# Extra PE keep-warm matmuls in the Gram, output-projection and inverse-apply phases of the delta layer

A Trainium2 kernel in raw Bass, reviewed for correctness before it was run.

## The reference

~~~python
import numpy as np
import jax
import jax.numpy as jnp
def _softmax(x, axis=-1):
    return jax.nn.softmax(x, axis=axis)
def _gelu(x):
    return jax.nn.gelu(x, approximate=True)
def _silu(x):
    return jax.nn.silu(x)
def _sigmoid(x):
    return jax.nn.sigmoid(x)
def _layernorm(x, axis=-1, eps=1e-05):
    m = jnp.mean(x, axis=axis, keepdims=True)
    v = jnp.var(x, axis=axis, keepdims=True)
    return (x - m) / jnp.sqrt(v + eps)
def _scatter_add(tgt, idx, src, axis=0):
    return tgt.at[idx].add(src)
def _segment_sum(src, seg, n):
    return jax.ops.segment_sum(src, seg, n)
kernel_name = 'mk_metaformer_d2_conv_nchw768_r4_e2e7c2'
def setup_inputs(seed: int=0):
    np.random.seed(seed)
    _w = jnp.asarray
    def _rec_inputs():
        import jax
        import jax.numpy as jnp
        _gk = jax.random.key(seed)
        x = -4.65e-05 + 0.9999 * jax.random.normal(jax.random.fold_in(_gk, 1), (16, 192, 16, 16), jnp.float32)
        return x
    x = _rec_inputs()
    def _L0_conv_setup():
        import jax, jax.numpy as jnp
        import numpy as np
        B, C_IN, C_OUT, H, W = (16, 192, 192, 16, 16)
        G = 16
        key = jax.random.key(seed)
        k1, k2 = jax.random.split(key)
        x = jax.random.normal(k1, (B, C_IN, H, W), dtype=jnp.float32)
        bound = float(np.sqrt(6.0 / (C_IN + C_OUT)))
        Wg = jax.random.uniform(k2, (G, C_OUT, C_IN), dtype=jnp.float32, minval=-bound, maxval=bound)
        bg = jnp.zeros((G, C_OUT), dtype=jnp.float32)
        return {'x': x, 'Wg': Wg, 'bg': bg}
    _L0_conv_all = _L0_conv_setup()
    _L0_conv_in = {k: v for k, v in _L0_conv_all.items() if k in ('Wg', 'bg')}
    del _L0_conv_all
    def _L0_ffn_setup():
        import jax, jax.numpy as jnp
        import numpy as np
        NUM_EXPERTS = 8
        TOP_K = 2
        INIT_STD = 0.02
        key = jax.random.key(seed)
        k = jax.random.split(key, 6)
        B, S, D, F, E = (2, 512, 192, 768, NUM_EXPERTS)
        hidden_states = jax.random.normal(k[0], (B, S, D), dtype=jnp.float32)
        gate_w = jax.random.normal(k[1], (D, E), dtype=jnp.float32) * (1.0 / np.sqrt(D))
        w_up = jax.random.normal(k[2], (E, D, F), dtype=jnp.float32) * INIT_STD
        b_up = jnp.zeros((E, F), dtype=jnp.float32)
        w_down = jax.random.normal(k[3], (E, F, D), dtype=jnp.float32) * INIT_STD
        b_down = jnp.zeros((E, D), dtype=jnp.float32)
        return {'hidden_states': hidden_states, 'gate_w': gate_w, 'w_up': w_up, 'b_up': b_up, 'w_down': w_down, 'b_down': b_down}
    _L0_ffn_all = _L0_ffn_setup()
    _L0_ffn_in = {k: v for k, v in _L0_ffn_all.items() if k in ('gate_w', 'w_up', 'b_up', 'w_down', 'b_down')}
    del _L0_ffn_all
    def _L1_conv_setup():
        import jax, jax.numpy as jnp
        import numpy as np
        CHUNK = 16
        def l2norm(x, eps=1e-06):
            return x * jax.lax.rsqrt(jnp.sum(x * x, axis=-1, keepdims=True) + eps)
        def delta_rule_chunked(q, k, v, beta):
            B, H, L, D = q.shape
            n = L // CHUNK
            def to_chunks(t):
                return jnp.moveaxis(t.reshape(B, H, n, CHUNK, *(t.shape[4:] if t.ndim > 4 else ())) if False else t.reshape(B, H, n, CHUNK, -1) if t.ndim == 4 else t.reshape(B, H, n, CHUNK), 2, 0)
            qc = jnp.moveaxis(q.reshape(B, H, n, CHUNK, D), 2, 0)
            kc = jnp.moveaxis(k.reshape(B, H, n, CHUNK, D), 2, 0)
            vc = jnp.moveaxis(v.reshape(B, H, n, CHUNK, D), 2, 0)
            bc = jnp.moveaxis(beta.reshape(B, H, n, CHUNK), 2, 0)
            strict = jnp.tril(jnp.ones((CHUNK, CHUNK), bool), -1)
            incl = jnp.tril(jnp.ones((CHUNK, CHUNK), bool))
            eye = jnp.eye(CHUNK, dtype=q.dtype)
            def step(S, inp):
                qi, ki, vi, bi = inp
                kk = jnp.einsum('bhid,bhjd->bhij', ki, ki)
                T = eye + jnp.where(strict, bi[..., :, None] * kk, 0.0)
                rhs = bi[..., None] * (vi - jnp.einsum('bhcd,bhde->bhce', ki, S))
                U = jax.scipy.linalg.solve_triangular(T, rhs, lower=True)
                qk = jnp.einsum('bhid,bhjd->bhij', qi, ki)
                O = jnp.einsum('bhcd,bhde->bhce', qi, S) + jnp.einsum('bhij,bhje->bhie', jnp.where(incl, qk, 0.0), U)
                S_new = S + jnp.einsum('bhcd,bhce->bhde', ki, U)
                return (S_new, O)
            S0 = jnp.zeros((B, H, D, D), q.dtype)
            _, O = jax.lax.scan(step, S0, (qc, kc, vc, bc))
            return jnp.moveaxis(O, 0, 2).reshape(B, H, L, D)
        key = jax.random.key(seed)
        ks = jax.random.split(key, 7)
        B, C, Hh, Ww = (8, 192, 16, 16)
        n_heads = 12
        s = 1.0 / np.sqrt(C)
        x = jax.random.normal(ks[0], (B, C, Hh, Ww), jnp.float32)
        Wq = jax.random.normal(ks[1], (C, C), jnp.float32) * s
        Wk = jax.random.normal(ks[2], (C, C), jnp.float32) * s
        Wv = jax.random.normal(ks[3], (C, C), jnp.float32) * s
        Wb = jax.random.normal(ks[4], (C, n_heads), jnp.float32) * s
        Wo = jax.random.normal(ks[5], (C, C), jnp.float32) * s
        return {'x': x, 'Wq': Wq, 'Wk': Wk, 'Wv': Wv, 'Wb': Wb, 'Wo': Wo}
    _L1_conv_all = _L1_conv_setup()
    _L1_conv_in = {k: v for k, v in _L1_conv_all.items() if k in ('Wq', 'Wk', 'Wv', 'Wb', 'Wo')}
    del _L1_conv_all
    def _L1_ffn_setup():
        import jax, jax.numpy as jnp
        import numpy as np
        TOP_K = 2
        key = jax.random.key(seed)
        ks = jax.random.split(key, 5)
        B, T, C, H, E = (4, 256, 192, 768, 8)
        x = jax.random.normal(ks[0], (B, T, C), dtype=jnp.float32)
        Wg = jax.random.normal(ks[1], (C, E), dtype=jnp.float32) * 0.02
        W1 = jax.random.normal(ks[2], (E, C, H), dtype=jnp.float32) * (1.0 / np.sqrt(C))
        b1 = jnp.zeros((E, H), dtype=jnp.float32)
        W2 = jax.random.normal(ks[3], (E, H, C), dtype=jnp.float32) * (1.0 / np.sqrt(H))
        b2 = jnp.zeros((E, C), dtype=jnp.float32)
        return {'x': x, 'Wg': Wg, 'W1': W1, 'b1': b1, 'W2': W2, 'b2': b2}
    _L1_ffn_all = _L1_ffn_setup()
    _L1_ffn_in = {k: v for k, v in _L1_ffn_all.items() if k in ('Wg', 'W1', 'b1', 'W2', 'b2')}
    del _L1_ffn_all
    return {'x': x, 'L0_conv_Wg': _L0_conv_in['Wg'], 'L0_conv_bg': _L0_conv_in['bg'], 'L0_ffn_gate_w': _L0_ffn_in['gate_w'], 'L0_ffn_w_up': _L0_ffn_in['w_up'], 'L0_ffn_b_up': _L0_ffn_in['b_up'], 'L0_ffn_w_down': _L0_ffn_in['w_down'], 'L0_ffn_b_down': _L0_ffn_in['b_down'], 'L1_conv_Wq': _L1_conv_in['Wq'], 'L1_conv_Wk': _L1_conv_in['Wk'], 'L1_conv_Wv': _L1_conv_in['Wv'], 'L1_conv_Wb': _L1_conv_in['Wb'], 'L1_conv_Wo': _L1_conv_in['Wo'], 'L1_ffn_Wg': _L1_ffn_in['Wg'], 'L1_ffn_W1': _L1_ffn_in['W1'], 'L1_ffn_b1': _L1_ffn_in['b1'], 'L1_ffn_W2': _L1_ffn_in['W2'], 'L1_ffn_b2': _L1_ffn_in['b2']}
def reference(x, L0_conv_Wg, L0_conv_bg, L0_ffn_gate_w, L0_ffn_w_up, L0_ffn_b_up, L0_ffn_w_down, L0_ffn_b_down, L1_conv_Wq, L1_conv_Wk, L1_conv_Wv, L1_conv_Wb, L1_conv_Wo, L1_ffn_Wg, L1_ffn_W1, L1_ffn_b1, L1_ffn_W2, L1_ffn_b2):
    import jax
    import jax.numpy as jnp
    def _L0_conv_ref(x, Wg, bg):
        import jax, jax.numpy as jnp
        import numpy as np
        B, C_IN, C_OUT, H, W = (16, 192, 192, 16, 16)
        G = 16
        Bb, C, Hh, Ww = x.shape
        H4, W4 = (Hh // 4, Ww // 4)
        xg = x.reshape(Bb, C, H4, 4, W4, 4).transpose(0, 2, 4, 3, 5, 1)
        xg = xg.reshape(Bb, H4, W4, 16, C)
        y = jnp.einsum('bhwgc,goc->bhwgo', xg, Wg) + bg
        O = y.shape[-1]
        y = y.reshape(Bb, H4, W4, 4, 4, O).transpose(0, 5, 1, 3, 2, 4)
        out = y.reshape(Bb, O, Hh, Ww)
        return out
    def _L0_ffn_ref(hidden_states, gate_w, w_up, b_up, w_down, b_down):
        import jax, jax.numpy as jnp
        import numpy as np
        NUM_EXPERTS = 8
        TOP_K = 2
        INIT_STD = 0.02
        B, S, D = hidden_states.shape
        E = gate_w.shape[1]
        x = hidden_states.reshape(-1, D)
        T = x.shape[0]
        logits = x @ gate_w
        probs = jax.nn.softmax(logits, axis=-1)
        top_w, top_i = jax.lax.top_k(probs, TOP_K)
        combine = jnp.zeros((T, E), dtype=x.dtype).at[jnp.arange(T)[:, None], top_i].add(top_w)
        h = jax.nn.gelu(jnp.einsum('td,edf->tef', x, w_up) + b_up, approximate=False)
        y = jnp.einsum('tef,efd->ted', h, w_down) + b_down[None, :, :]
        out = jnp.einsum('ted,te->td', y, combine)
        return out.reshape(B, S, D)
    def _L1_conv_ref(x, Wq, Wk, Wv, Wb, Wo):
        import jax, jax.numpy as jnp
        import numpy as np
        CHUNK = 16
        def l2norm(x, eps=1e-06):
            return x * jax.lax.rsqrt(jnp.sum(x * x, axis=-1, keepdims=True) + eps)
        def delta_rule_chunked(q, k, v, beta):
            B, H, L, D = q.shape
            n = L // CHUNK
            def to_chunks(t):
                return jnp.moveaxis(t.reshape(B, H, n, CHUNK, *(t.shape[4:] if t.ndim > 4 else ())) if False else t.reshape(B, H, n, CHUNK, -1) if t.ndim == 4 else t.reshape(B, H, n, CHUNK), 2, 0)
            qc = jnp.moveaxis(q.reshape(B, H, n, CHUNK, D), 2, 0)
            kc = jnp.moveaxis(k.reshape(B, H, n, CHUNK, D), 2, 0)
            vc = jnp.moveaxis(v.reshape(B, H, n, CHUNK, D), 2, 0)
            bc = jnp.moveaxis(beta.reshape(B, H, n, CHUNK), 2, 0)
            strict = jnp.tril(jnp.ones((CHUNK, CHUNK), bool), -1)
            incl = jnp.tril(jnp.ones((CHUNK, CHUNK), bool))
            eye = jnp.eye(CHUNK, dtype=q.dtype)
            def step(S, inp):
                qi, ki, vi, bi = inp
                kk = jnp.einsum('bhid,bhjd->bhij', ki, ki)
                T = eye + jnp.where(strict, bi[..., :, None] * kk, 0.0)
                rhs = bi[..., None] * (vi - jnp.einsum('bhcd,bhde->bhce', ki, S))
                U = jax.scipy.linalg.solve_triangular(T, rhs, lower=True)
                qk = jnp.einsum('bhid,bhjd->bhij', qi, ki)
                O = jnp.einsum('bhcd,bhde->bhce', qi, S) + jnp.einsum('bhij,bhje->bhie', jnp.where(incl, qk, 0.0), U)
                S_new = S + jnp.einsum('bhcd,bhce->bhde', ki, U)
                return (S_new, O)
            S0 = jnp.zeros((B, H, D, D), q.dtype)
            _, O = jax.lax.scan(step, S0, (qc, kc, vc, bc))
            return jnp.moveaxis(O, 0, 2).reshape(B, H, L, D)
        B, C, Hh, Ww = x.shape
        L = Hh * Ww
        n_heads = Wb.shape[1]
        D = C // n_heads
        t = x.reshape(B, C, L).transpose(0, 2, 1)
        def heads(z):
            return z.reshape(B, L, n_heads, D).transpose(0, 2, 1, 3)
        q = l2norm(heads(jax.nn.silu(t @ Wq)))
        k = l2norm(heads(jax.nn.silu(t @ Wk)))
        v = heads(jax.nn.silu(t @ Wv))
        beta = jax.nn.sigmoid(t @ Wb).transpose(0, 2, 1)
        o = delta_rule_chunked(q, k, v, beta)
        o = o.transpose(0, 2, 1, 3).reshape(B, L, C)
        y = o @ Wo
        out = t + y
        return out.transpose(0, 2, 1).reshape(B, C, Hh, Ww)
    def _L1_ffn_ref(x, Wg, W1, b1, W2, b2):
        import jax, jax.numpy as jnp
        import numpy as np
        TOP_K = 2
        E = Wg.shape[-1]
        logits = jnp.einsum('btc,ce->bte', x, Wg)
        probs = jax.nn.softmax(logits, axis=-1)
        top_vals, top_idx = jax.lax.top_k(probs, TOP_K)
        gates = (jax.nn.one_hot(top_idx, E, dtype=probs.dtype) * top_vals[..., None]).sum(-2)
        h = jax.nn.relu(jnp.einsum('btc,ech->bteh', x, W1) + b1)
        y = jnp.einsum('bteh,ehc->btec', h, W2) + b2
        out = jnp.einsum('bte,btec->btc', gates, y)
        return out
    def _gn(v, G=32, eps=1e-05):
        B_, C_, H_, W_ = v.shape
        g = v.reshape(B_, G, C_ // G, H_, W_)
        m = jnp.mean(g, axis=(2, 3, 4), keepdims=True)
        s = jnp.var(g, axis=(2, 3, 4), keepdims=True)
        return ((g - m) / jnp.sqrt(s + eps)).reshape(v.shape)
    def _ln_c(v, eps=1e-06):
        m = jnp.mean(v, axis=1, keepdims=True)
        s = jnp.var(v, axis=1, keepdims=True)
        return (v - m) / jnp.sqrt(s + eps)
    def _ln_t(v, eps=1e-05):
        m = jnp.mean(v, axis=-1, keepdims=True)
        s = jnp.var(v, axis=-1, keepdims=True)
        return (v - m) / jnp.sqrt(s + eps)
    def _to_tokens(v):
        B_, C_, H_, W_ = v.shape
        return v.reshape(B_, C_, H_ * W_).transpose(0, 2, 1)
    def _from_tokens(t, like):
        B_, C_, H_, W_ = like.shape
        return t.transpose(0, 2, 1).reshape(B_, C_, H_, W_)
    x = x + _L0_conv_ref(_ln_c(x), L0_conv_Wg, L0_conv_bg)
    t = _to_tokens(x)
    t = t + _L0_ffn_ref(_ln_t(t), L0_ffn_gate_w, L0_ffn_w_up, L0_ffn_b_up, L0_ffn_w_down, L0_ffn_b_down)
    x = _from_tokens(t, x)
    x = x + _L1_conv_ref(_ln_c(x), L1_conv_Wq, L1_conv_Wk, L1_conv_Wv, L1_conv_Wb, L1_conv_Wo)
    t = _to_tokens(x)
    t = t + _L1_ffn_ref(_ln_t(t), L1_ffn_Wg, L1_ffn_W1, L1_ffn_b1, L1_ffn_W2, L1_ffn_b2)
    x = _from_tokens(t, x)
    return x
_drawn_inputs = setup_inputs
def setup_inputs(seed=0):
    import zlib
    import numpy as np
    out = dict(_drawn_inputs(seed))
    spreads = {'L0_conv_bg': (0.0, 0.1),
     'L0_ffn_b_up': (0.0, 0.706),
     'L0_ffn_b_down': (0.0, 0.1),
     'L1_ffn_b1': (0.0, 0.8),
     'L1_ffn_b2': (0.0, 0.8)}
    factors = {}
    for name, (base, spread) in spreads.items():
        noise = np.random.default_rng([zlib.crc32(name.encode()), seed]).standard_normal(out[name].shape)
        drawn = base * np.exp(spread * noise) if base else spread * noise
        out[name] = jnp.asarray(drawn.astype(out[name].dtype))
    for name, factor in factors.items():
        out[name] = (out[name] * factor).astype(out[name].dtype)
    return out
~~~

## The kernel before

This version passed the check below.

Parts that the change does not touch are left out, as marked.

~~~python
import math
from contextlib import ExitStack
import concourse.bass as bass
from concourse import mybir
F32 = mybir.dt.float32
F32R = mybir.dt.float32r
BF16 = mybir.dt.bfloat16
I32 = mybir.dt.int32
U32 = mybir.dt.uint32
ALU = mybir.AluOpType
ACT = mybir.ActivationFunctionType
AX_X = mybir.AxisListType.X
P = 128
def spread(ap, axis, n):
    wide = ap.unsqueeze(axis)
    shape = list(wide.shape)
    shape[axis] = n
    return wide.broadcast_to(shape)
def repeat(eng, trips, body):
    body(0)
    if trips > 1:
        with eng.Fori(1, trips) as i:
# ... lines 23 to 34 left out
class Order:
# ... lines 36 to 47 left out
    def leave(self, trips):
        self.base, self.k, self.it, self.per = self.base + self.per * trips, 0, 0, 0
def keep_warm(pe, place, ones, times):
    rows, n = place.shape
    wide = spread(ones[:], 1, n // P) if n > P else ones[:, 0:n]
    for _ in range(times):
        pe.matmul(place, ones[:, 0:rows], wide, start=n == 512, stop=True, skip_group_check=True)
def metaformer(nc, x, conv_w, conv_b, moe_args, delta_args, out):
    B, C, H, W = x.shape
    L = H * W
    T = B * L
    NT = T // P
    CK = C // 2
    NG = conv_w.shape[0]
    GS = 4
    E = moe_args[0][0].shape[1]
    FF = moe_args[0][1].shape[2]
    FK = FF // P
    FH = FF // 2
    TAIL = C - P
    SLOT_TILES = 2 * NT + E - 1
    assert SLOT_TILES % 2 == 1
    assert T & (T - 1) == 0 and 2 * NT + 1 <= 256
    AHEAD = 2
    LISTED = SLOT_TILES + AHEAD
    with ExitStack() as top:
        def sb(name, shape, dt=F32, ctx=top):
            return ctx.enter_context(nc.sbuf_tensor(name, shape, dt))
        def ps(name, shape, dt=F32, ctx=top):
            return ctx.enter_context(nc.psum_tensor(name, shape, dt))
        def sem(name):
            return top.enter_context(nc.semaphore(name))
        def dram(name, shape, dt=F32):
            return nc.dram_tensor(name, shape, dt, kind="Internal").ap()
# ... lines 82 to 84 left out
        ident = sb("ident", [P, P])
        ones = sb("ones", [P, P])
        before = sb("before", [P, P])
        mean_w = sb("mean_w", [CK, CK])
# ... lines 89 to 106 left out
        with ExitStack() as c, nc.Block() as block:
            iota_i = sb("iota_i", [P, P], I32, c)
            @block.gpsimd
            def _(pool):
                order = Order(pool, const_pool)
                order.mark(pool.memset(ident[:], 0.0))
                order.mark(pool.memset(before[:], 1.0))
                order.mark(pool.memset(ones[:], 1.0))
                order.mark(pool.memset(zeros[:], 0.0))
                order.mark(pool.memset(mean_w[:], 1.0 / C))
# ... lines 117 to 137 left out
        STATS_MARKS = 2 * GS + 1
# ... lines 139 to 177 left out
        def moe(n, act_fn, w1, w2, b2, ctx, load, next_eps):
            gate_w = moe_args[n][0]
            nm = lambda s: f"{s}{n}"
            Q = 4
            STRIP = P // Q
# ... lines 183 to 188 left out
            GROUPS = NT // Q
            PART = 8
            PARTS = 2 * NT // PART
            with ExitStack() as rc:
# ... lines 193 to 238 left out
                XN_OUT = 32 * (GROUPS // 4)
                with nc.Block() as block:
# ... lines 241 to 256 left out
                    def _(pe):
# ... lines 258 to 286 left out
                        flat = lambda t: t[:].rearrange("p e t -> p (e t)")
                        pe.matmul(psN[:, 0:E], ones[:], upto_t[:, :, NT - 1], start=True, stop=True).then_inc(rank_psum, 1)
                        pe.matmul(psR[:, 0:E * NT], before[:], flat(taken), start=True, stop=False)
                        pe.matmul(psR[:, 0:E * NT], ones[:], flat(before_t), start=False, stop=True).then_inc(rank_psum, 1)
                        for c in range(PARTS):
                            pe.wait_ge(ids_ready, 3 * PART * (c + 1))
# ... lines 293 to 343 left out
                    def _(v):
# ... lines 345 to 384 left out
                        step(v.tensor_copy(tiles[:], tilesi[:]))
                        step(v.tensor_tensor_scan(upto[:], ones[:, 0:E], tiles[:], 0.0, ALU.mult, ALU.add))
                        step(v.tensor_tensor(base[:], upto[:], tiles[:], ALU.subtract))
                        v.wait_ge(rank_psum, 2)
# ... lines 389 to 434 left out
            with ExitStack() as tc:
# ... lines 436 to 451 left out
                TRIPS = SLOT_TILES // 2
                LAST = SLOT_TILES - 1
                with nc.Block() as block:
# ... lines 455 to 530 left out
                    def _(v):
                        v.tensor_copy(xT_tail[TAIL:TAIL + 2, :, :], spread(ones[TAIL:TAIL + 2, :], 1, 2)).then_inc(ones_set, 1)
                        def x_rest(tile, u):
                            v.wait_ge(xT_ready, tile + 1)
# ... lines 535 to 578 left out
            with ExitStack() as gc:
                HALF = NT // 2
# ... lines 581 to 586 left out
                TRIPS = NT // 4
# ... lines 588 to 631 left out
        def delta(ctx):
            wq, wk, wv, wb, wo = delta_args
            NH = wb.shape[1]
            D = C // NH
            K = 16
            HC = NH // 2
            PAIRS = HC // 2
            STRIP = 2 * K
            NS = P // STRIP
            QUADS = B // NS
            QT = NT // QUADS
            UT = QT // 2
            UNITS = 2 * QUADS
            STEPS = 2 * UT
            SYS = UT * NS * 2
            HG = P // SYS
            HS = NH // HG
            FIRST = {2: (1, 4), 3: (4, 6), 4: (6, 7), 5: (7, 8), 6: (8, 9), 7: (9, 10)}
            SPREAD = {0: (1, 4), 1: (4, 6), 2: (6, 7), 3: (7, 8), 4: (8, 9), 5: (9, 10), 6: (10, 11), 7: (11, 12)}
            LATE, LAST = (12, 14), (14, K)
# ... lines 652 to 684 left out
            kk_rows = dram("kk_rows", [UNITS, SYS, K, C])
            x_rows = dram("x_rows", [UNITS, SYS, K, C])
            names = ("d_weights", "d_const", "d_pads", "d_pool", "d_dve", "t_ready", "t_turned", "t_copied", "qk_psum", "v_psum", "qk_act", "v_act",
                     "squares", "gates", "roots", "scaled", "k_subs", "kq_turned", "kq_copied", "gram", "kk_done", "mt_done",
                     "kk_out", "kk_in", "x_done", "x_out", "x_in", "c_psum", "parted", "w_copied", "u_psum", "u_ready", "s_psum", "s_ready",
                     "q_psum", "q_copied", "o_psum", "o_copied_d", "y_psum_d", "y_copied", "y_added", "squared", "summed", "combined", "fetched0", "fetched1")
            S = {s: sem("d_" + s) for s in names}
            halves_of = lambda ap: ap.rearrange("p (b t) -> p b t", t=K)[:, 0:4:3, :]
            def padded(ap):
                return ap.rearrange("p (x b) d -> p x (b d)", b=2).rearrange("p x (b d) -> p x b d", d=D)[:, :, 0:4:3, :]
            def by_pair(ap):
                return ap.rearrange("p (x b d) -> p x b d", b=2, d=D)
            def slot(h, m):
                return (h % 2) * UT + m
            def updates(h, c):
                return (h // 2) * (2 * STEPS - 1) + (h % 2) * STEPS + c
            def in_halves(ap):
                return ap.rearrange("c x (b t) -> c x b t", t=K)[:, :, 0:4:3, :]
            with nc.Block() as block:
                @block.gpsimd
                def _(pool):
                    order = Order(pool, S["d_pool"])
                    order.mark(pool.iota(strip_i[:, 0, :], pattern=[[1, STRIP]], base=0, channel_multiplier=0))
                    order.mark(pool.iota(strip_i[:, 1, :], pattern=[[0, STRIP]], base=0, channel_multiplier=1))
                    order.mark(pool.memset(blocks[:], 1.0))
                    order.wait()
                    order.mark(pool.affine_select(out=blocks[:], in_=blocks[:], compare_op=ALU.is_ge, fill=0.0, base=0,
                                                  pattern=[[-D, HC], [0, D]], channel_multiplier=1))
                    order.wait()
                    pool.affine_select(out=blocks[:], in_=blocks[:], compare_op=ALU.is_ge, fill=0.0, base=D - 1,
                                       pattern=[[D, HC], [0, D]], channel_multiplier=-1).then_inc(S["d_const"], 1)
                    pool.wait_ge(S["d_dve"], 1)
                    order.mark(pool.memset(inv[:], 0.0))
                    for t in (q_T, w_T, u_pad):
                        pool.memset(t[:], 0.0).then_inc(S["d_pads"], 1)
                    order.wait()
                    pool.affine_select(out=inv[:], in_=inv[:], compare_op=ALU.not_equal, fill=1.0, base=0,
                                       pattern=[[1, K], [0, HS], [-1, K]], channel_multiplier=0).then_inc(S["d_pads"], 1)
                @block.sync
                def _(sp):
                    def fetch_pairs(h):
                        if h >= 2:
                            sp.wait_ge(S["combined"], UT * (h - 1))
                        for m in range(UT):
                            sp.dma_start(got[:, h % 2, m, :, :], pair_rows[h * UT + m]).then_inc(S[f"fetched{h % 2}"], 16)
                    fetch_pairs(0)
                    for n, w in enumerate((wq, wk, wv, wb)):
                        sp.dma_start(w_all[:, :, n * C:n * C + w.shape[1]], w.rearrange("(k c) o -> c k o", k=2)).then_inc(S["d_weights"], 16)
                    sp.dma_start(w_o[:], wo.rearrange("(k c) o -> c k o", k=2)).then_inc(S["d_weights"], 16)
                    fetch_pairs(1)
                    for h in range(UNITS):
                        if h + 2 < UNITS:
                            fetch_pairs(h + 2)
                        tokens = lambda rows: rows[h].rearrange("(n g b) s c -> g b s n c", g=NS, b=2)
                        places = [(g, b, STRIP * g + K * b) for g in range(NS) for b in range(2)]
                        at = slice(slot(h, 0), slot(h, 0) + UT)
                        sp.wait_ge(S["kk_done"], 2 * UT * (h + 1))
                        for g, b, p0 in places:
                            sp.dma_start(tokens(kk_rows)[g, b], x_T[p0:p0 + K, at, b, :]).then_inc(S["kk_out"], 16)
                        sp.wait_ge(S["kk_out"], 128 * (h + 1))
                        for f in range(HG):
                            sp.dma_start(kk[SYS * f:SYS * (f + 1), :, :, :].rearrange("p s h t -> p s (h t)"),
                                         kk_rows[h, :, :, f * HS * K:(f + 1) * HS * K]).then_inc(S["kk_in"], 16)
                        sp.wait_ge(S["x_done"], h + 1)
                        for f in range(HG):
                            sp.dma_start(x_rows[h, :, :, f * HS * K:(f + 1) * HS * K],
                                         inv[SYS * f:SYS * (f + 1), :, :, :].rearrange("p s h t -> p s (h t)")).then_inc(S["x_out"], 16)
                        sp.wait_ge(S["x_out"], 16 * HG * (h + 1))
                        for g, b, p0 in places:
                            sp.dma_start(x_T[p0:p0 + K, at, b, :], tokens(x_rows)[g, b]).then_inc(S["x_in"], 16)
                    sp.wait_ge(S["x_in"], 128 * UNITS)
                @block.tensor
                def _(pe):
                    pe.wait_ge(S["d_weights"], 16 * 5)
                    pe.wait_ge(S["d_dve"], 1)
                    keep_warm(pe, bank[:, 7, :], ones, 4)
                    def turn_tokens(h, m):
                        tile, u = h * UT + m, m % 2
                        pe.wait_ge(S["t_ready"], tile + 1)
                        if tile:
                            pe.wait_ge(S["qk_act"], tile)
                        for k in range(2):
                            last = pe.transpose(bank[0:CK, 6, k * P:(k + 1) * P], tn[:, u, k * CK:(k + 1) * CK], ident[:])
                        last.then_inc(S["t_turned"], 1)
                    def project_qk(h, m):
                        tile, u = h * UT + m, m % 2
                        pe.wait_ge(S["t_copied"], tile + 1)
                        for k in range(2):
                            last = pe.matmul(bank[:, 6, 0:2 * C], tT[:, u, k, :], w_all[:, k, 0:2 * C], start=k == 0, stop=k == 1)
                        last.then_inc(S["qk_psum"], 1)
                    def project_v(h, m):
                        tile, u = h * UT + m, m % 2
                        pe.wait_ge(S["t_copied"], tile + 1)
                        if tile:
                            pe.wait_ge(S["v_act"], 2 * tile)
                        for k in range(2):
                            last = pe.matmul(bank[:, 7, 0:C + NH], tT[:, u, k, :], w_all[:, k, 2 * C:3 * C + NH], start=k == 0, stop=k == 1)
                        last.then_inc(S["v_psum"], 1)
                    def tokens_step(h, c):
                        m = c // 2
                        if c % 2 == 0:
                            if m:
                                project_v(h, m - 1)
                            turn_tokens(h, m)
                        else:
                            project_qk(h, m)
                            if m == UT - 1:
                                project_v(h, m)
                    def turn_keys(h, m):
                        tile, b0 = h * UT + m, 4 * (m % 2)
                        if m == 0:
                            pe.wait_ge(S["scaled"], 3 * h + 3)
                        if tile >= 2:
                            pe.wait_ge(S["kq_copied"], 4 * (tile - 1))
                        if h >= 2 and m < 2:
                            pe.wait_ge(S["y_copied"], (h - 2) * UT + 3 + m)
                        if h < 2 and m == 1:
                            pe.wait_ge(S["v_act"], 2 * UT * (h + 1))
                        for x, lo in enumerate((C, C + CK, 0, CK)):
                            last = pe.transpose(bank[0:CK, b0 + 3, x * P:(x + 1) * P], raw[:, slot(h, m), lo:lo + CK], ident[:])
                        last.then_inc(S["kq_turned"], 1)
                    def grams(h, m):
                        tile, u, b0 = h * UT + m, m % 2, 4 * (m % 2)
                        pe.wait_ge(S["kq_copied"], 4 * tile + 4)
                        if tile >= 2:
                            pe.wait_ge(S["mt_done"], tile - 1)
                        for f in range(2):
                            for g in range(NS):
                                for a in range(PAIRS):
                                    rows = slice(STRIP * a, STRIP * (a + 1))
                                    last = pe.matmul(bank[STRIP * g:STRIP * (g + 1), b0 + a, f * P:(f + 1) * P],
                                                     k_T[rows, u, f, STRIP * g:STRIP * (g + 1)], kq_m[rows, u, f * NS + g, :],
                                                     start=True, stop=True, tile_position=(STRIP * a, STRIP * g))
                        last.then_inc(S["gram"], 1)
                    def both(h):
                        turn_keys(h, 0)
                        for m in range(UT):
                            if m + 1 < UT:
                                turn_keys(h, m + 1)
                            grams(h, m)
                    def outputs(h, m):
                        tile, n, b0 = h * UT + m, slot(h, m), 4 * (m % 2)
                        if m == 0:
                            pe.wait_ge(S["u_ready"], STEPS * (h + 1))
                            pe.wait_ge(S["q_copied"], UT * (h + 1))
                            pe.wait_ge(S["s_ready"], updates(h, STEPS - h % 2))
                        if m == 1 and h + 2 < UNITS:
                            pe.wait_ge(S["qk_act"], UT * (h + 3))
                            pe.wait_ge(S["v_act"], 2 * UT * (h + 3))
                        if m >= 2:
                            pe.wait_ge(S["y_copied"], tile - 1)
                        for f in range(2):
                            for g in range(NS):
                                rows = slice(STRIP * g, STRIP * (g + 1))
                                pe.matmul(bank[0:CK, b0 + g, f * STRIP:(f + 1) * STRIP], o_q[rows, n, f * CK:(f + 1) * CK], ident[rows, rows],
                                          start=f == 0, stop=False, skip_group_check=True, tile_position=(STRIP * g, 0))
                        for f in range(2):
                            for b in range(2):
                                for a in range(PAIRS):
                                    for g in range(NS):
                                        rows = slice(STRIP * g, STRIP * (g + 1))
                                        last = pe.matmul(bank[STRIP * a:STRIP * (a + 1), b0 + g, f * STRIP:(f + 1) * STRIP],
                                                         u_pad[rows, n, f * HC + 2 * a + b, :], qk_T[rows, n, 4 * a + 2 * f + b, :],
                                                         start=False, stop=True, skip_group_check=True, tile_position=(STRIP * g, STRIP * a))
                        last.then_inc(S["o_psum"], 1)
                    def back(h, m):
                        tile, u, b0 = h * UT + m, m % 2, 4 * (m % 2)
                        pe.wait_ge(S["o_copied_d"], tile + 1)
                        for f in range(2):
                            last = pe.matmul(bank[:, b0, P:P + C], o_T[:, u, f, :], w_o[:, f, :], start=f == 0, stop=f == 1)
                        last.then_inc(S["y_psum_d"], 1)
                    def out_of(h):
                        outputs(h, 0)
                        for m in range(UT):
                            if m + 1 < UT:
                                outputs(h, m + 1)
                            back(h, m)
                    def apply_inverse(h, m):
                        tile, n, b0 = h * UT + m, slot(h, m), 4 * (m % 2)
                        if m == 0:
                            pe.wait_ge(S["x_in"], 128 * (h + 1))
                            pe.wait_ge(S["scaled"], 3 * h + 3)
                        if m < 2:
                            if h + 1 < UNITS:
                                pe.wait_ge(S["mt_done"], (h + 1) * UT + 3 + m)
                            else:
                                pe.wait_ge(S["y_copied"], (h - 1) * UT + 3 + m)
                        else:
                            pe.wait_ge(S["parted"], 2 * (tile - 1))
                        for x in range(2):
                            for f in range(2):
                                for a in range(PAIRS):
                                    here, at = (1 + x) * C + f * CK + STRIP * a, (2 * x + f) * 2 * STRIP
                                    there = (4 * a + 2 * f) * K
                                    for g in range(NS):
                                        rows = slice(STRIP * g, STRIP * (g + 1))
                                        last = pe.matmul(bank[STRIP * a:STRIP * (a + 1), b0 + g, at:at + 2 * STRIP], raw[rows, n, here:here + STRIP],
                                                         x_T[rows, n, :, there:there + STRIP].rearrange("p s (b t) -> p b s t", b=2),
                                                         start=True, stop=True, skip_group_check=True, tile_position=(STRIP * g, STRIP * a))
                        last.then_inc(S["c_psum"], 1)
                    def scan_step(h, c):
                        n, sub, first = slot(h, c // 2), c % 2, h % 2 == 0 and c == 0
                        tile, done, buf = h * UT + c // 2, updates(h, c), c % 2
                        if c == 0:
                            pe.wait_ge(S["parted"], 2 * UT * (h + 1))
                            pe.wait_ge(S["k_subs"], 2 * UT * (h + 1))
                            keep_warm(pe, bank[:, 7, :], ones, 2)
                        if sub == 0:
                            pe.wait_ge(S["w_copied"], 2 * tile + 2)
                            if h or c:
                                pe.wait_ge(S["u_ready"], h * STEPS + c)
                            for f in range(2):
                                for g in range(NS):
                                    last = pe.matmul(bank[STRIP * g:STRIP * (g + 1), 4, f * CK:(f + 1) * CK], y_T[:, n, f, STRIP * g:STRIP * (g + 1)],
                                                     ident[0:CK, 0:CK], start=f == 0, stop=True, skip_group_check=True, tile_position=(0, STRIP * g))
                        if not first:
                            pe.wait_ge(S["s_ready"], done)
                            for f in range(2):
                                for g in range(NS):
                                    last = pe.matmul(bank[STRIP * g:STRIP * (g + 1), 4, f * CK:(f + 1) * CK],
                                                     w_T[:, n, f * NS + g, STRIP * sub:STRIP * (sub + 1)], state[:, buf, g, f, :],
                                                     start=False, stop=True, skip_group_check=True, tile_position=(0, STRIP * g))
                        last.then_inc(S["u_psum"], 1)
                        if not first:
                            if sub == 0 and tile:
                                pe.wait_ge(S["q_copied"], tile)
                            for f in range(2):
                                for g in range(NS):
                                    last = pe.matmul(bank[STRIP * g:STRIP * (g + 1), 5, f * CK:(f + 1) * CK],
                                                     q_T[:, n, f * NS + g, STRIP * sub:STRIP * (sub + 1)], state[:, buf, g, f, :],
                                                     start=f == 0 and (sub == 0 or h % 2 == 0 and c == 1), stop=sub == 1,
                                                     skip_group_check=True, tile_position=(0, STRIP * g))
                            if sub:
                                last.then_inc(S["q_psum"], 1)
                        if h % 2 and c == 0:
                            for f in range(2):
                                for g in range(NS):
                                    pe.matmul(bank[0:CK, g, f * CK:(f + 1) * CK], ident[0:CK, 0:CK], state[:, buf, g, f, :],
                                              start=f == 0, stop=False, skip_group_check=True)
                        pe.wait_ge(S["u_ready"], h * STEPS + c + 1)
                        if h % 2 == 0 or c < STEPS - 1:
                            for f in range(2):
                                for g in range(NS):
                                    rows = slice(STRIP * g, STRIP * (g + 1))
                                    last = pe.matmul(bank[0:CK, g, f * CK:(f + 1) * CK], k_sub[rows, n, sub, f * CK:(f + 1) * CK],
                                                     padded(u_pad[rows, n, f * HC:(f + 1) * HC, :]), start=f == 0 and first, stop=True,
                                                     skip_group_check=True, tile_position=(STRIP * g, 0))
                            last.then_inc(S["s_psum"], 1)
                            if h + 2 >= UNITS:
                                keep_warm(pe, bank[:, 4, 384:512], ones, 1)
                    for h in range(2):
                        for c in range(STEPS):
                            tokens_step(h, c)
                        both(h)
                    for m in range(UT):
                        apply_inverse(0, m)
                    for h in range(UNITS):
                        for c in range(STEPS):
                            scan_step(h, c)
                            if h + 2 < UNITS:
                                tokens_step(h + 2, c)
                        out_of(h)
                        if h + 2 < UNITS:
                            both(h + 2)
                        if h + 1 < UNITS:
                            for m in range(UT):
                                apply_inverse(h + 1, m)
                @block.scalar
                def _(act):
                    act.wait_ge(S["d_dve"], 1)
                    def copy_tokens(h, m):
                        tile, u = h * UT + m, m % 2
                        act.wait_ge(S["t_turned"], tile + 1)
                        if tile >= 2:
                            act.wait_ge(S["v_psum"], tile - 1)
                        act.activation(tT[:, u, :, :], bank[0:CK, 6, 0:2 * P].rearrange("c (k t) -> c k t", k=2), ACT.Copy).then_inc(S["t_copied"], 1)
                    def silu_qk(h, m):
                        tile = h * UT + m
                        act.wait_ge(S["qk_psum"], tile + 1)
                        if h >= 2 and m == 0:
                            act.wait_ge(S["kq_turned"], UT * (h - 1))
                            act.wait_ge(S["c_psum"], UT * (h - 1))
                            act.wait_ge(S["k_subs"], 2 * UT * (h - 1))
                        act.activation(raw[:, slot(h, m), 0:2 * C], bank[:, 6, 0:2 * C], ACT.Silu).then_inc(S["qk_act"], 1)
                    def square(h, m):
                        tile, u = h * UT + m, m % 2
                        act.wait_ge(S["qk_act"], tile + 1)
                        if tile >= 2:
                            act.wait_ge(S["summed"], tile - 1)
                        act.activation(sq[:, u, :], raw[:, slot(h, m), 0:2 * C], ACT.Square).then_inc(S["squared"], 1)
                    def silu_v(h, m):
                        tile = h * UT + m
                        act.wait_ge(S["v_psum"], tile + 1)
                        if h and m == 0:
                            act.wait_ge(S["scaled"], 3 * h)
                        act.activation(raw[:, slot(h, m), 2 * C:3 * C], bank[:, 7, 0:C], ACT.Silu).then_inc(S["v_act"], 1)
                        act.activation(beta[:, m, :], bank[:, 7, C:C + NH], ACT.Copy).then_inc(S["v_act"], 1)
                    def tokens_step(h, c):
                        m = c // 2
                        if c % 2 == 0:
                            if m:
                                silu_v(h, m - 1)
                            copy_tokens(h, m)
                        else:
                            silu_qk(h, m)
                            square(h, m)
                            if m == UT - 1:
                                silu_v(h, m)
                    def roots(h):
                        act.wait_ge(S["v_act"], 2 * UT * (h + 1))
                        act.activation(beta[:], beta[:], ACT.Sigmoid).then_inc(S["gates"], 1)
                        act.wait_ge(S["gates"], h + 1)
                        act.activation(beta[:], beta[:], ACT.Sqrt).then_inc(S["roots"], 1)
                        act.wait_ge(S["squares"], h + 1)
                        act.activation(ss[:], ss[:], ACT.Sqrt, bias=eps[1e-6][:, 0:1]).then_inc(S["roots"], 1)
                    def copy_keys(h, m):
                        tile, u, n, turned = h * UT + m, m % 2, slot(h, m), bank[0:CK, 4 * (m % 2) + 3, :]
                        act.wait_ge(S["kq_turned"], tile + 1)
                        if tile >= 2:
                            act.wait_ge(S["gram"], tile - 1)
                        act.activation(k_T[:, u, :, :], turned[:, 0:2 * P].rearrange("c (f t) -> c f t", f=2), ACT.Copy).then_inc(S["kq_copied"], 1)
                        kq = turned.rearrange("c (x y t) -> c y x t", x=2, t=STRIP)
                        for b in range(2):
                            act.activation(kq_m[:, u, :, 2 * b * STRIP:2 * (b + 1) * STRIP].rearrange("c y (x t) -> c y x t", x=2), kq,
                                           ACT.Copy, scale=in_sub[0:CK, b:b + 1]).then_inc(S["kq_copied"], 1)
                        if h == 0 and m == 0:
                            act.wait_ge(S["d_pads"], 4)
                        if h >= 2 and m == 0:
                            act.wait_ge(S["q_psum"], UT * (h - 1))
                        act.activation(in_halves(q_T[:, n, :, :]), turned[:, 2 * P:4 * P].rearrange("c (y b t) -> c y b t", b=2, t=K),
                                       ACT.Copy, scale=-1.0).then_inc(S["kq_copied"], 1)
                    def copy_grams(h, m):
                        tile, n, b0 = h * UT + m, slot(h, m), 4 * (m % 2)
                        act.wait_ge(S["gram"], tile + 1)
                        if h >= 2 and m == 0:
                            act.wait_ge(S["c_psum"], UT * (h - 1))
                        for b in range(2):
                            act.activation(x_T[:, n, b, :].rearrange("p (a y t) -> p a y t", a=PAIRS, t=K),
                                           bank[:, b0:b0 + PAIRS, 0:2 * P].rearrange("p a (y k b t) -> p a y k b t", y=4, k=2, b=2)[:, :, :, 0, b, :],
                                           ACT.Copy, scale=not_sub[:, b:b + 1]).then_inc(S["kk_done"], 1)
                    def both(h):
# ... lines 1026 to 1030 left out
                    def copy_outputs(h, m):
                        tile, u, b0 = h * UT + m, m % 2, 4 * (m % 2)
                        act.wait_ge(S["o_psum"], tile + 1)
                        if tile >= 2:
                            act.wait_ge(S["y_psum_d"], tile - 1)
                        act.activation(o_T[:, u, :, :].rearrange("c f (g t) -> c g f t", g=NS),
                                       bank[0:CK, b0:b0 + NS, 0:2 * STRIP].rearrange("c g (f t) -> c g f t", f=2), ACT.Copy).then_inc(S["o_copied_d"], 1)
                    def copy_y(h, m):
                        tile = h * UT + m
# ... lines 1040 to 1057 left out
                    def part_heads(h, m):
                        tile, u, b0 = h * UT + m, m % 2, 4 * (m % 2)
                        act.wait_ge(S["c_psum"], tile + 1)
                        if tile >= 2:
                            act.wait_ge(S["w_copied"], 2 * (tile - 1))
                        for b in range(2):
                            act.activation(parted[:, u, b, :, :, :].rearrange("c y g t -> c g y t"),
                                           bank[0:CK, b0:b0 + NS, 0:8 * STRIP].rearrange("c g (y b t) -> c g y b t", b=2, t=STRIP)[:, :, :, b, :],
                                           ACT.Copy, scale=in_sub[0:CK, b:b + 1]).then_inc(S["parted"], 1)
                    def scan_step(h, c):
# ... lines 1068 to 1105 left out
                def _(v):
# ... lines 1107 to 1172 left out
                    def mask_grams(h, m):
                        tile, n, b0 = h * UT + m, slot(h, m), 4 * (m % 2)
                        v.wait_ge(S["kk_done"], 2 * tile + 2)
                        if h >= 2:
                            v.wait_ge(S["o_psum"], tile - QT + 1)
                        v.tensor_tensor(qk_T[:, n, :, :].rearrange("p (a y) t -> p a y t", a=PAIRS),
                                        bank[:, b0:b0 + PAIRS, 0:2 * P].rearrange("p a (y k t) -> p a y k t", k=2, t=STRIP)[:, :, :, 1, :],
                                        spread(spread(causal[:], 1, 4), 1, PAIRS), ALU.mult).then_inc(S["mt_done"], 1)
                    def add_outputs(h):
# ... lines 1182 to 1300 left out
        with ExitStack() as m0:
# ... lines 1302 to 1304 left out
            with ExitStack() as a:
                xc = sb("xc", [CK, 2, T], ctx=a)
                xn = sb("xn", [CK, 2, T], ctx=a)
                BLK = 512
                NB = T // BLK
                GRP = 4
# ... lines 1311 to 1508 left out
_INS = ['x', 'L0_conv_Wg', 'L0_conv_bg', 'L0_ffn_gate_w', 'L0_ffn_w_up', 'L0_ffn_b_up', 'L0_ffn_w_down', 'L0_ffn_b_down',
        'L1_conv_Wq', 'L1_conv_Wk', 'L1_conv_Wv', 'L1_conv_Wb', 'L1_conv_Wo', 'L1_ffn_Wg', 'L1_ffn_W1', 'L1_ffn_b1',
        'L1_ffn_W2', 'L1_ffn_b2']
_OUTS = [((16, 192, 16, 16), 'float32')]
def kernel(**inputs):
# ... lines 1514 to 1519 left out
    for name in _INS:
        a = _np.ascontiguousarray(inputs[name])
        arrays[f"in_{name}_dram"] = a
        aps[name] = nc.dram_tensor(f"in_{name}_dram", a.shape, _mybir.dt.from_np(a.dtype), kind="ExternalInput").ap()
    (shape, dtype), = _OUTS
    out = nc.dram_tensor("out_0_dram", shape, _mybir.dt.from_np(_np.dtype(dtype)), kind="ExternalOutput").ap()
# ... lines 1526 to 1531 left out
~~~

## The change

The change aims to keep TensorE's clock gate open through parts of the delta layer where PE waits on ScalarE and VectorE. It issues one dummy `ones` matmul per tile after `grams`, after `back` and ahead of the products in `apply_inverse`. Each dummy writes PSUM columns that the phase does not use, without `start`, so no live value should change. No semaphore count is touched.

~~~diff
--- before.py
+++ after.py
@@ -821,8 +821,9 @@
                         for m in range(UT):
                             if m + 1 < UT:
                                 turn_keys(h, m + 1)
                             grams(h, m)
+                            keep_warm(pe, bank[:, 4 * (m % 2) + 2, 384:512], ones, 1)
                     def outputs(h, m):
                         tile, n, b0 = h * UT + m, slot(h, m), 4 * (m % 2)
                         if m == 0:
                             pe.wait_ge(S["u_ready"], STEPS * (h + 1))
@@ -852,8 +853,9 @@
                         pe.wait_ge(S["o_copied_d"], tile + 1)
                         for f in range(2):
                             last = pe.matmul(bank[:, b0, P:P + C], o_T[:, u, f, :], w_o[:, f, :], start=f == 0, stop=f == 1)
                         last.then_inc(S["y_psum_d"], 1)
+                        keep_warm(pe, bank[:, b0 + 1, 256:512], ones, 1)
                     def out_of(h):
                         outputs(h, 0)
                         for m in range(UT):
                             if m + 1 < UT:
@@ -870,8 +872,9 @@
                             else:
                                 pe.wait_ge(S["y_copied"], (h - 1) * UT + 3 + m)
                         else:
                             pe.wait_ge(S["parted"], 2 * (tile - 1))
+                        keep_warm(pe, bank[:, b0 + 3, 256:512], ones, 1)
                         for x in range(2):
                             for f in range(2):
                                 for a in range(PAIRS):
                                     here, at = (1 + x) * C + f * CK + STRIP * a, (2 * x + f) * 2 * STRIP
~~~

## The check

The check is the build for the chip, then a run in the instruction-level simulator with its race detector on. The run must end, and the outputs must be finite and agree with the reference within bounds. The ways it can end:

A. it passes
B. a data race: two accesses to the same memory (SBUF, PSUM or DRAM) that nothing orders, a PSUM bank conflict among them
C. a semaphore race: a wait that different increments can meet, or an increment or clear that is not ordered with a wait and can change what the wait sees
D. deadlock or hang: instructions wait on each other for ever, whether the build finds the cycle, the simulator stops, or the run times out
E. NaN or inf turns up in an output or on the way
F. wrong values: finite, but they differ from the reference by more than the check allows
G. a read of memory that was never written or still holds another tile's data, or an access out of bounds
H. the build refuses the kernel: no space, an operand or instruction that the hardware rules do not allow, or a check of the builder such as low-precision accumulation
I. the chip stops the program with an error

## The review, before the run

**Sizes.** B=16, T=4096, NT=32, C=192, CK=96, NS=4, PAIRS=3, UT=4, UNITS=8. The parity offset is `b0 = 4 * (m % 2)`. None of the new matmuls carries an increment, so all semaphore totals stay as they were and no new wait can deadlock.

**Shapes.** For 256 columns, `spread(ones[:], 1, 2)` gives a [128, 2, 128] moving operand. This is the same form as the existing 512-column call. The 128-column form with `start=False` is already used on `bank[:, 4, 384:512]`. Every output stays within one bank.

**`apply_inverse`, bank b0+3, columns 256:512.**
- The dummy comes after all the waits.
- For m >= 2, `parted >= 2 * (tile - 1)` means `part_heads` has finished with this parity's banks.
- For m < 2, the `mt_done` or `y_copied` wait covers the previous grams or outputs.
- `copy_keys`, which read columns 256:512, was covered earlier when `grams` waited on `kq_copied`.
- `silu_v` on bank 7 is covered by the `v_act` waits in `turn_keys` or `outputs`.
- The real products use columns 0:256 with `start=True`. Safe.

**`back`, bank b0+1, columns 256:512.**
- `o_copied_d >= tile + 1` has been waited for, so `copy_outputs` has finished with b0..b0+3.
- The y result that ACT reads next lies in bank b0, a different bank.
- The ACT copy for tile m+1 is in the other parity's four banks.
- The next `outputs` in this bank comes from PE itself, with `start=f == 0`. Safe.

**`both`, bank b0+2, columns 384:512.** This is the place that deserves the least trust.
- `grams` writes banks b0+a for a = 0, 1, 2, columns 0:256, on all four quadrants. Its last matmul posts `last.then_inc(S["gram"], 1)`, and only then does PE issue the dummy into b0+2.
- ACT's `copy_grams` waits on `act.wait_ge(S["gram"], tile + 1)` and reads `bank[:, b0:b0 + PAIRS, 0:2 * P]`, which includes b0+2. Its other wait, `c_psum`, concerns an older unit.
- Nothing therefore orders the dummy write against ACT's read. At h=0, m=0, PE writes bank 2 columns 384:512 while ACT, released by gram = 1, reads banks 0, 1 and 2.
- DVE's `mask_grams` follows on the same banks after `kk_done`. That wait is not tied to the dummy either.
- The columns are disjoint, but the bank and all four quadrants are the same. The Trainium skill's PSUM page says that two engines on one bank and quadrant collide even at disjoint columns, and that the guard must be by bank.
- The existing code keeps this discipline. `mask_grams` waits for `kk_done >= 2 * tile + 2`, although it needs none of ACT's output and both sides only read. The old dummy in bank 4 is issued only after `u_ready`, when that bank has no reader.
- Bank b0+3 would have been free here, since `kq_copied` had already been waited for. Issuing the dummy before the `gram` increment would also have ordered it.

**Written-bits and values.**
- In `both`, grams' `start=True` on all quadrants cleared the bits, so the dummy overwrites.
- In `back` and `apply_inverse` it may add 128 to old values, in columns that are restarted before anyone reads them.
- Bank 3, partitions 96 to 127, is not cleared by the visible delta code. The dummy may add to whatever an earlier stage left there, but nothing visible reads that strip. This is a small remaining risk of NaN or an unwritten read, and it comes after the first Gram tile.
- The scan state is restarted with `start` after `out_of`, so the dummies do not disturb it.

A detector that compared PSUM by bytes alone would let the change pass, because the columns are disjoint. That is the main way this forecast could be wrong.

Chances: A 15, B 75, C 1, D 1, E 2, F 2, G 2, H 1, I 1.

Forecast: B.

## The result

The version failed with a data race.

~~~text
PsumBankConflict: PSUM bank conflict (core 0): Activation READ(bank) and the earlier PE WRITE(bank) both use PSUM bank 2, partitions 0-31, and nothing orders them: the earlier instruction is PE instruction #2386 and engine Activation is only synchronized with PE instructions through #2385. Two engines may not access one 2048-byte PSUM bank within the same 32-partition quadrant at the same time, reads included and whether or not their bytes overlap (here partitions 0-127 on PE and 0-127 on Activation): the bank is one single-ported RAM per partition and the hardware does not arbitrate. On trn2 the NEFF runs to completion and NRT reports TRAINIUM_NC_ERROR_TYPE_PSUM_COLLISION (NRT_EXEC_COMPLETED_WITH_ERR, code 1004), a colliding read can return corrupted data and a colliding Activation or DVE write is mostly dropped; measured for every pairing of a PE write, an Activation read or write and a DVE read or write in one block, clean across quadrants and across banks. Order the two with a semaphore wait, or put them on different banks. (neuron-cc's scheduler fences such pairs, in a pass concourse does not run; Tile serializes the accesses to each PSUM bank.)
Prior Instruction I-3827 :  PE Matmult out=[dt.float32@bank_set+1408:[[4096, 128], [1, 128]]] in=[dt.float32@ones_set:[[128, 128], [1, 128]], dt.float32@ones_set:[[128, 128], [1, 128]]] start_tensor_calc=False stop_tensor_calc=True tile_size=(128, 128) tile_position=(0, 0) 
Current Instruction I-10783 : ACT Activation wait:S[d_gram]>=1 out=[dt.float32@x_T_set:[[3072, 128], [1, 192]]] in=[dt.float32@bank_set:[[4096, 128], [512, 3], [64, 4], [1, 16]], 0, dt.float32@not_sub_set:[[2, 128], [1, 1]], 0] func=ActivationFunctionType.Copy  update:S[d_kk_done]++1
~~~

## The repair

A later version passed the same check. Against the failing version:

~~~diff
--- before.py
+++ after.py
@@ -41,23 +41,23 @@
         return ins
     def wait(self):
         self.eng.wait_ge(self.sem, self.it * self.per + (self.base + self.k))
     def trip(self, i, per):
         self.it, self.per, self.k = i, per, 0
     def end_trip(self):
         assert self.k == self.per, f"the body leaves {self.k} marks"
     def leave(self, trips):
         self.base, self.k, self.it, self.per = self.base + self.per * trips, 0, 0, 0
-def keep_warm(pe, place, ones, times):
+def keep_warm(pe, place, ones, times, fresh=False):
     rows, n = place.shape
     wide = spread(ones[:], 1, n // P) if n > P else ones[:, 0:n]
     for _ in range(times):
-        pe.matmul(place, ones[:, 0:rows], wide, start=n == 512, stop=True, skip_group_check=True)
+        pe.matmul(place, ones[:, 0:rows], wide, start=fresh, stop=True, skip_group_check=True)
 def metaformer(nc, x, conv_w, conv_b, moe_args, delta_args, out):
     B, C, H, W = x.shape
     L = H * W
     T = B * L
     NT = T // P
     CK = C // 2
     NG = conv_w.shape[0]
     GS = 4
     E = moe_args[0][0].shape[1]
@@ -751,19 +751,19 @@
                                          inv[SYS * f:SYS * (f + 1), :, :, :].rearrange("p s h t -> p s (h t)")).then_inc(S["x_out"], 16)
                         sp.wait_ge(S["x_out"], 16 * HG * (h + 1))
                         for g, b, p0 in places:
                             sp.dma_start(x_T[p0:p0 + K, at, b, :], tokens(x_rows)[g, b]).then_inc(S["x_in"], 16)
                     sp.wait_ge(S["x_in"], 128 * UNITS)
                 @block.tensor
                 def _(pe):
                     pe.wait_ge(S["d_weights"], 16 * 5)
                     pe.wait_ge(S["d_dve"], 1)
-                    keep_warm(pe, bank[:, 7, :], ones, 4)
+                    keep_warm(pe, bank[:, 7, :], ones, 4, fresh=True)
                     def turn_tokens(h, m):
                         tile, u = h * UT + m, m % 2
                         pe.wait_ge(S["t_ready"], tile + 1)
                         if tile:
                             pe.wait_ge(S["qk_act"], tile)
                         for k in range(2):
                             last = pe.transpose(bank[0:CK, 6, k * P:(k + 1) * P], tn[:, u, k * CK:(k + 1) * CK], ident[:])
                         last.then_inc(S["t_turned"], 1)
                     def project_qk(h, m):
@@ -802,33 +802,33 @@
                             pe.wait_ge(S["v_act"], 2 * UT * (h + 1))
                         for x, lo in enumerate((C, C + CK, 0, CK)):
                             last = pe.transpose(bank[0:CK, b0 + 3, x * P:(x + 1) * P], raw[:, slot(h, m), lo:lo + CK], ident[:])
                         last.then_inc(S["kq_turned"], 1)
                     def grams(h, m):
                         tile, u, b0 = h * UT + m, m % 2, 4 * (m % 2)
                         pe.wait_ge(S["kq_copied"], 4 * tile + 4)
                         if tile >= 2:
                             pe.wait_ge(S["mt_done"], tile - 1)
+                        keep_warm(pe, bank[:, b0 + 3, 384:512], ones, 1, fresh=True)
                         for f in range(2):
                             for g in range(NS):
                                 for a in range(PAIRS):
                                     rows = slice(STRIP * a, STRIP * (a + 1))
                                     last = pe.matmul(bank[STRIP * g:STRIP * (g + 1), b0 + a, f * P:(f + 1) * P],
                                                      k_T[rows, u, f, STRIP * g:STRIP * (g + 1)], kq_m[rows, u, f * NS + g, :],
                                                      start=True, stop=True, tile_position=(STRIP * a, STRIP * g))
                         last.then_inc(S["gram"], 1)
                     def both(h):
                         turn_keys(h, 0)
                         for m in range(UT):
                             if m + 1 < UT:
                                 turn_keys(h, m + 1)
                             grams(h, m)
-                            keep_warm(pe, bank[:, 4 * (m % 2) + 2, 384:512], ones, 1)
                     def outputs(h, m):
                         tile, n, b0 = h * UT + m, slot(h, m), 4 * (m % 2)
                         if m == 0:
                             pe.wait_ge(S["u_ready"], STEPS * (h + 1))
                             pe.wait_ge(S["q_copied"], UT * (h + 1))
                             pe.wait_ge(S["s_ready"], updates(h, STEPS - h % 2))
                         if m == 1 and h + 2 < UNITS:
                             pe.wait_ge(S["qk_act"], UT * (h + 3))
                             pe.wait_ge(S["v_act"], 2 * UT * (h + 3))
@@ -885,19 +885,19 @@
                                                          x_T[rows, n, :, there:there + STRIP].rearrange("p s (b t) -> p b s t", b=2),
                                                          start=True, stop=True, skip_group_check=True, tile_position=(STRIP * g, STRIP * a))
                         last.then_inc(S["c_psum"], 1)
                     def scan_step(h, c):
                         n, sub, first = slot(h, c // 2), c % 2, h % 2 == 0 and c == 0
                         tile, done, buf = h * UT + c // 2, updates(h, c), c % 2
                         if c == 0:
                             pe.wait_ge(S["parted"], 2 * UT * (h + 1))
                             pe.wait_ge(S["k_subs"], 2 * UT * (h + 1))
-                            keep_warm(pe, bank[:, 7, :], ones, 2)
+                            keep_warm(pe, bank[:, 7, :], ones, 2, fresh=True)
                         if sub == 0:
                             pe.wait_ge(S["w_copied"], 2 * tile + 2)
                             if h or c:
                                 pe.wait_ge(S["u_ready"], h * STEPS + c)
                             for f in range(2):
                                 for g in range(NS):
                                     last = pe.matmul(bank[STRIP * g:STRIP * (g + 1), 4, f * CK:(f + 1) * CK], y_T[:, n, f, STRIP * g:STRIP * (g + 1)],
                                                      ident[0:CK, 0:CK], start=f == 0, stop=True, skip_group_check=True, tile_position=(0, STRIP * g))
                         if not first:
~~~

## Which parts matter

Each of these was run through the same check:

- the repair without its part at lines 894 to 894 (from `keep_warm(pe, bank[:, 7, :], ones, 2)`) of the failing version: passed the check
- only the part of the repair at lines 825 to 825 (from `keep_warm(pe, bank[:, 4 * (m % 2) + 2, 384:512], ones, 1)`) of the failing version: read memory that it had not written, or went out of bounds ("RuntimeError: Attempt to read data for psum tensor bank (id: 14) accessed memory that's potentially conflicting with /   - psH0 (line 77, ")
- the repair without its part at lines 54 to 54 (from `pe.matmul(place, ones[:, 0:rows], wide, start=n == 512, stop=True, ski`) of the failing version: read memory that it had not written, or went out of bounds ("RuntimeError: Attempt to read data for psum tensor bank (id: 14) accessed memory that's potentially conflicting with /   - psH0 (line 77, ")
- the repair without its part at lines 760 to 760 (from `keep_warm(pe, bank[:, 7, :], ones, 4)`) of the failing version: read memory that it had not written, or went out of bounds ("RuntimeError: Attempt to read data for psum tensor bank (id: 14) accessed memory that's potentially conflicting with /   - psR0 (line 77, ")
- the repair without its part at lines 811 to 811 (from `for f in range(2):`) of the failing version: read memory that it had not written, or went out of bounds ("RuntimeError: Attempt to read data for psum tensor bank (id: 14) accessed memory that's potentially conflicting with /   - psH0 (line 77, ")
- only the part of the repair at lines 50 to 50 (from `def keep_warm(pe, place, ones, times):`) of the failing version: failed with a data race, as before

## Why

**The race.** In `both`, each tile runs `grams(h, m)` and then `keep_warm(pe, bank[:, 4 * (m % 2) + 2, 384:512], ones, 1)`. Inside `grams`, the last product posts `last.then_inc(S["gram"], 1)`, so the increment fires when that product completes and does not cover the dummy, which comes later in PE's program. ACT's `copy_grams` waits on `act.wait_ge(S["gram"], tile + 1)` (and, for h >= 2 and m = 0, on `c_psum` of an older unit) and then reads `bank[:, b0:b0 + PAIRS, 0:2 * P]`. With PAIRS = 3 that is banks b0 to b0+2.

The message fits the first tile. The prior instruction writes at `bank_set+1408`, and 1408 = 2 × 512 + 384, which is bank 2, column 384. The ACT instruction waits for `S[d_gram]>=1`, so its tile is 0 (h = 0, m = 0), and its pattern `[512, 3]` covers banks 0, 1 and 2. ACT is synchronised with PE through #2385, which the wait identifies as the last Gram product. The dummy is #2386, the very next PE instruction. The columns do not overlap, but the bank and quadrants are the same.

**A second fault behind it.** Removing only that call (line 825) ends the race report, but the run then fails on a read that conflicts with `psH0`. The code points to the dummy in `apply_inverse`, `bank[:, b0 + 3, 256:512]`. It covers all 128 partitions and has 256 columns, so `start=n == 512` is false. For even m the bank is bank 3. All visible earlier delta writes to bank 3 go to `bank[0:CK, ...]` with CK = 96, so partitions 96 to 127 still belong to an earlier tensor. A matmul without `start` adds to what is there wherever the written-bit is set, and that addition is a read. For odd m the bank is 7, which the four 512-column warm-ups started and wrote in full.

**What the repair does.**
- Line 825, deletion: removes the racing write. This cures the reported race, because no dummy in `both` now follows the `gram` increment into a bank that `copy_grams` reads.
- Line 811, new dummy in `grams` on `bank[:, b0 + 3, 384:512]` with `fresh=True`: it sits after the `kq_copied` wait, so ACT has finished with that bank. It also precedes the products, so the `gram` increment covers it. Its `start` clears the written-bits of bank b0+3 on all four quadrants, so the later dummy overwrites where nothing has been written. Leaving this part out brings back the `psH0` message.
- Lines 50 and 54, the `fresh` parameter: they let a 128-column dummy carry `start`. Without line 54 the new dummy has n = 128 and no start, and the `psH0` message returns. Line 50 alone changes nothing; the race appears as before.
- Line 760: needed only because line 54 drops the n == 512 rule. Without it the first warm-ups accumulate into bank 7, and the message names `psR0`.
- Line 894: not needed; the repair without it passed. Bank 7 has been fully written by then.

**Not settled.** The `psH0` message as printed does not name the reading instruction, so the place in `apply_inverse` is inferred from the code and from the cure. The whole repair without the deletion at 825 was not run. Leaving the racing dummy out and adding `start` to the `apply_inverse` dummy alone was not run either. VectorE's `mask_grams` reads the same three banks, and its `kk_done` wait does not cover the dummy, but no run reports that pair.

## On a chip

The race can do harm on a chip: the Trainium skill's PSUM page reports that a TensorE write and a ScalarE read of one bank and quadrant raise `PSUM_COLLISION` even at disjoint columns, and that the reads mostly return wrong data, which here would enter `x_T`. Whether the dummy and the copy overlap in time on silicon was not run. The second fault would, where the written-bits are set, add onto leftovers in partitions 96 to 127 of bank 3, which no code shown reads, so there only the checker is shown to object.

## The review in hindsight

The review was right. The deciding step was placing the increment against the dummy: `grams` posts `last.then_inc(S["gram"], 1)`, "and only then does PE issue the dummy into b0+2", while ACT reads `bank[:, b0:b0 + PAIRS, 0:2 * P]`. It also named h = 0, m = 0 and judged by bank rather than by column.

There is one real flaw. It closed the `apply_inverse` dummy with "Safe" on ordering grounds, and later set the strip aside because "nothing visible reads that strip". A matmul without `start` is itself a reader of its output wherever the written-bits are set, so no later reader is needed. `bank[0:CK, ...]` with CK = 96 against `bank[:, b0 + 3, 256:512]` over 128 partitions shows partitions 96 to 127 of bank 3 not written by the visible delta code. The review saw this and rightly placed it after the first Gram tile, but rated it as small. The run with only the race removed fails on a read that fits this place.

Its remark that "Bank b0+3 would have been free here" is right about ordering. Without a `start` on that dummy the version still fails, as the run without line 54 shows.

## What to carry to other kernels

When a filler matmul is added after the one that carries the semaphore increment, check whether any engine released by that increment, directly or through a further semaphore, touches the same PSUM bank and quadrant; disjoint columns do not help. Issue the filler before the increment and in a bank whose readers have already been waited for. A matmul without `start` reads its output wherever the written-bit is set, so check that every element of it, not only the rows the real work uses, has been started or written by the current tensor. A filler with `start` clears the written-bits of the whole bank on every quadrant it writes, so check also that no accumulation group is open there.
